# A change to a kernel

A Trainium2 kernel in Tile for eight cores. Each change is traced through the code before it is run; then its result is given, and at the end why.

## The inputs

From the reference program:

~~~python
kernel_name = 'mk_flamingo_gated_d1_seqx_r4_896e5e'
~~~

The reference program's inputs, by name, type and shape, before any split over the cores:

~~~text
x: bfloat16 [32, 256, 256]
ctx_1024: bfloat16 [32, 256, 256]
g_xattn: bfloat16 [1]
g_ffn: bfloat16 [1]
L0_xattn_Wq: bfloat16 [256, 256]
L0_xattn_bq: bfloat16 [256]
L0_xattn_Wk: bfloat16 [256, 256]
L0_xattn_bk: bfloat16 [256]
L0_xattn_Wv: bfloat16 [256, 256]
L0_xattn_bv: bfloat16 [256]
L0_xattn_Wo: bfloat16 [256, 256]
L0_xattn_bo: bfloat16 [256]
L0_ffn_w_gate: bfloat16 [768, 256]
L0_ffn_w_up: bfloat16 [768, 256]
L0_ffn_w_down: bfloat16 [256, 768]
~~~

## The kernel

This version passes the check below.

~~~python
import numpy as np
import ml_dtypes
import concourse.bass as bass
from concourse import mybir
from concourse.kernels.custom_comms.operand import get_peer_info
from concourse.libnrt import PhysicalAddress, logical_to_physical_core_id
F32 = mybir.dt.float32
BF = mybir.dt.bfloat16
I16 = mybir.dt.int16
U16 = mybir.dt.uint16
I8 = mybir.dt.int8
ALU = mybir.AluOpType
ACTF = mybir.ActivationFunctionType
AX = mybir.AxisListType
G8 = [list(range(8))]
W = 178
QMAX = 32767.0
def input_shard_spec():
    c = ("core_a", "core_b", "hbm")
    return {"x": (c, None, None), "ctx_1024": (c, None, None), "L0_ffn_w_gate": (c, None), "L0_ffn_w_up": (c, None), "L0_ffn_w_down": (None, c)}
def _consts():
    bf = ml_dtypes.bfloat16
    p = np.arange(128)
    ident = np.eye(128)
    perm = np.zeros((128, 128))
    perm[p, p ^ 8] = 1.0
    inv = 1.0 / 10000.0 ** (np.arange(0, 16, 2) / 16.0)
    f = np.arange(256)[:, None] * inv[None, :]
    emb = np.concatenate([f, f], -1)
    cos, sin = np.cos(emb).T, np.sin(emb).T
    sin = sin * np.where(np.arange(16) < 8, -1.0, 1.0)[:, None]
    cos, sin = np.tile(cos, (8, 1)), np.tile(sin, (8, 1))
    j = np.arange(W)
    m0 = (np.abs(p[:, None] - j[None]) <= 50)
    m1 = (np.abs(p[:, None] + 50 - j[None]) <= 50)
    mneg = np.where(np.concatenate([m0, m1], 1), 0.0, -240000.0)
    ones = np.zeros((128, 2, 32))
    ones[:, 0, :16] = 1
    ones[:, 1, 16:] = 1
    big = np.concatenate([ident, perm, cos, sin, mneg, ones.reshape(128, 64)], 1).astype(bf)
    me = ((p // 16) % 2 == 0)
    f32 = np.concatenate([ident, np.stack([me, ~me], 1)], 1).astype(np.float32)
    return np.ascontiguousarray(big), np.ascontiguousarray(f32)
def kernel(tc, ins, outs):
    nc = tc.nc
    V, S, P, T = nc.vector, nc.scalar, nc.gpsimd, nc.tensor
    out = outs[0]
    pid = nc.sync.partition_id()
    big_np, f32_np = _consts()
    cb_d = nc.inline_tensor(big_np, name="cbig")
    cf_d = nc.inline_tensor(f32_np, name="cf32")
    NB = big_np.shape[1]
    with tc.sbuf_pool(name="c", bufs=1) as cp, tc.sbuf_pool(name="w", bufs=3) as wp, tc.psum_pool(name="ps", bufs=1) as pp:
        n = [0]
        def bigps(dt=F32, cols=1024):
            n[0] += 1
            return pp.tile([128, cols], dt, name=f"b{n[0]}", tag="big", bufs=3)
        def sps(shape, dt=F32):
            n[0] += 1
            return pp.tile(shape, dt, name=f"s{n[0]}", tag="g", bufs=2)
        table = [None, None]
        def act(o, i, f, **kw):
            r = S.activation(o, i, f, **kw)
            tc.add_manual_dep(r.ins, table[0].ins.name, mybir.DependencyInfo(mybir.DependencyClass.NoSync, mybir.DependencyReason.DATA), reason="act table")
            table[1] = r
            return r
        def load_table(name):
            r = S.preload_act_table_set(name)
            if table[1] is not None:
                tc.add_manual_dep(r.ins, table[1].ins.name, mybir.DependencyInfo(mybir.DependencyClass.NoSync, mybir.DependencyReason.DATA), reason="act table")
            table[0] = r
        g2 = cp.tile([128, 2], BF, name="g2")
        xt = cp.tile([128, 8, 256], BF, name="xt")
        ct = cp.tile([128, 8, 256], BF, name="ct", tag="L2")
        wn = cp.tile([128, 4, 2, 256], BF, name="wn")
        cb = cp.tile([128, NB], BF, name="cb")
        cf = cp.tile([128, 130], F32, name="cf")
        b6 = cp.tile([6, 128], BF, name="b6")
        bo = cp.tile([128, 256], BF, name="bo")
        wff = cp.tile([128, 704], BF, name="wff")
        def lw(i, k):
            nc.scalar.dma_start(out=wn[:, i], in_=ins["L0_xattn_" + k].rearrange("(c p) f -> p c f", p=128))
        def lx(dst, k, h):
            nc.sync.dma_start(out=dst[:, 4 * h : 4 * h + 4], in_=ins[k][2 * h : 2 * h + 2].rearrange("b (h p) f -> p (b h) f", p=128))
        nc.sync.dma_start(out=cb[:], in_=cb_d[:, :])
        lw(0, "Wk")
        lx(ct, "ctx_1024", 0)
        lx(xt, "x", 0)
        lw(1, "Wq")
        for i, k in enumerate(("bk", "bq", "bv")):
            nc.gpsimd.dma_start(out=b6[2 * i : 2 * i + 2, :], in_=ins["L0_xattn_" + k].rearrange("(c p) -> c p", p=128))
        lw(2, "Wv")
        nc.sync.dma_start(out=cf[:], in_=cf_d[:, :])
        lx(ct, "ctx_1024", 1)
        lx(xt, "x", 1)
        lw(3, "Wo")
        load_table("natural_log_exp_and_others")
        vp = cp.tile([128, 8, 8, 2, 32], BF, name="vp", tag="L1")
        V.memset(vp[:], 0.0)
        V.memset(wff[96:128, 0:512], 0.0)
        for i, k in enumerate(("g_xattn", "g_ffn")):
            nc.gpsimd.dma_start(out=g2[:, i : i + 1], in_=ins[k][:].partition_broadcast(128))
        nc.gpsimd.dma_start(out=bo[:], in_=ins["L0_xattn_bo"][:].partition_broadcast(128))
        for i, k in enumerate(("w_gate", "w_up")):
            nc.gpsimd.dma_start(out=wff[0:96, i * 256 : i * 256 + 256], in_=ins["L0_ffn_" + k][:, :])
        nc.gpsimd.dma_start(out=wff[:, 512:704].rearrange("p (c f) -> p c f", f=96), in_=ins["L0_ffn_w_down"].rearrange("(c p) f -> p c f", p=128))
        ident, perm = cb[:, 0:128], cb[:, 128:256]
        tab = cb[:, 256:768].rearrange("p (v f) -> p v f", v=2)
        mneg = cb[:, 768 : 768 + 2 * W]
        ones2 = cb[:, 768 + 2 * W : 768 + 2 * W + 64].rearrange("p (a b) -> p a b", a=2)
        identf, me = cf[:, 0:128], cf[:, 128:130]
        onesf = cp.tile([1, 128], F32, name="onesf")
        V.memset(onesf[:], 1.0)
        wT = cp.tile([128, 4, 2, 2, 256], BF, name="wT")
        def wtrans(i, eng):
            nv = 2 if i < 2 else 1
            ps = sps([128, nv * 512], BF)
            for v in range(nv):
                for kc in range(2):
                    for oc in range(2):
                        o = v * 512 + kc * 256 + oc * 128
                        T.transpose(ps[:, o : o + 128], wn[:, i, oc, kc * 128 : kc * 128 + 128], perm if v else ident)
            eng(wT[:, i, 0:nv].rearrange("p v k f -> p (v k f)"), ps[:])
        cT = cp.tile([128, 2, 1024], BF, name="cT", tag="L4")
        xT = cp.tile([128, 2, 1024], BF, name="xT")
        def trans_half(src, dst, h, eng):
            ps = sps([128, 2, 512], BF)
            for kc in range(2):
                for t in range(4):
                    T.transpose(ps[:, kc, t * 128 : t * 128 + 128], src[:, 4 * h + t, kc * 128 : kc * 128 + 128], ident)
            eng(dst[:, :, h * 512 : h * 512 + 512], ps[:])
        def layernorm(src, dst, t0, nt):
            n[0] += 1
            st = cp.tile([128, nt, 6], F32, name=f"st{n[0]}")
            mv = cp.tile([128, nt, 2], F32, name=f"mv{n[0]}")
            rs = cp.tile([128, nt], F32, name=f"rs{n[0]}")
            for t in range(nt):
                V.bn_stats(st[:, t], src[:, t0 + t])
                V.bn_aggr(mv[:, t], st[:, t])
            V.tensor_scalar_add(rs[:], mv[:, :, 1], 1e-5)
            act(rs[:], rs[:], ACTF.Ln)
            act(rs[:], rs[:], ACTF.Exp, scale=-0.5)
            for t in range(nt):
                V.tensor_scalar(out=dst[:, t0 + t], in0=src[:, t0 + t], scalar1=mv[:, t, 0:1], scalar2=rs[:, t : t + 1], op0=ALU.subtract, op1=ALU.mult)
        xn = cp.tile([128, 8, 256], BF, name="xn", tag="L3")
        wtrans(0, S.copy)
        trans_half(ct, cT, 0, S.copy)
        layernorm(xt, xn, 0, 4)
        wtrans(1, V.tensor_copy)
        bps = sps([128, 6], BF)
        T.transpose(bps[:], b6[:], ident[0:6, 0:6])
        bcol = cp.tile([128, 6], BF, name="bcol")
        V.tensor_copy(bcol[:], bps[:])
        bps2 = sps([128, 8])
        T.matmul(bps2[:, 0:4], lhsT=ident, rhs=bcol[:, 0:4], start=True, stop=True)
        T.matmul(bps2[:, 4:8], lhsT=perm, rhs=bcol[:, 0:4], start=True, stop=True)
        bias = cp.tile([128, 2, 4], F32, name="bias")
        V.tensor_copy(bias[:].rearrange("p a b -> p (a b)"), bps2[:])
        kT = cp.tile([128, 2, 1024], BF, name="kT")
        kE = cp.tile([128, 2, 2, 1024], BF, name="kE", tag="L6")
        qT = cp.tile([128, 2, 1024], BF, name="qT")
        def qk(i, h, blk, on_act):
            src, dst = ((cT, kT), (xT, qT))[i]
            hs = slice(h * 512, h * 512 + 512)
            ps = bigps()
            for v in range(2):
                for kc in range(2):
                    T.matmul(ps[:, v * 512 : v * 512 + 512], lhsT=wT[:, i, v, kc, blk * 128 : blk * 128 + 128], rhs=src[:, kc, hs], start=kc == 0, stop=kc == 1)
            t = wp.tile([128, 2, 2, 256], BF, name="t", bufs=3)
            if on_act:
                kb = wp.tile([128, 2, 2, 256], BF, name="kb", bufs=3)
                for v in range(2):
                    act(kb[:, v], ps[:, v * 512 : v * 512 + 512].rearrange("p (a b) -> p a b", a=2), ACTF.Identity, bias=bias[:, v, i * 2 + blk : i * 2 + blk + 1])
                V.tensor_tensor(out=t[:], in0=kb[:], in1=tab.unsqueeze(2).to_broadcast([128, 2, 2, 256]), op=ALU.mult)
            else:
                for v in range(2):
                    V.scalar_tensor_tensor(out=t[:, v], in0=ps[:, v * 512 : v * 512 + 512].rearrange("p (a b) -> p a b", a=2), scalar=bias[:, v, i * 2 + blk : i * 2 + blk + 1], in1=tab[:, v].unsqueeze(1).to_broadcast([128, 2, 256]), op0=ALU.add, op1=ALU.mult)
            d = dst[:, blk, hs]
            V.tensor_add(d.rearrange("p (a b) -> p a b", a=2), t[:, 0], t[:, 1])
            if i == 0:
                for par in range(2):
                    V.tensor_scalar(out=kE[:, par, blk, hs], in0=d, scalar1=me[:, par : par + 1], scalar2=None, op0=ALU.mult)
        def vproj(t0):
            ps = sps([128, 2, 256])
            for t in range(2):
                for kc in range(2):
                    T.matmul(ps[:, t], lhsT=cT[:, kc, (t0 + t) * 128 : (t0 + t) * 128 + 128], rhs=wT[:, 2, 0, kc], start=kc == 0, stop=kc == 1)
            p5 = ps[:].rearrange("p t (a b d) -> p t a b d", b=2, d=16)
            for par in range(2):
                V.tensor_copy(vp[:, t0 : t0 + 2, :, par, par * 16 : par * 16 + 16], p5[:, :, :, par])
        oT = cp.tile([128, 2, 1024], BF, name="oT")
        pex = {}
        def scores(b, blk):
            for par in range(2):
                tiles = [bigps(), bigps()]
                for rg in range(4):
                    o = (rg % 2) * 512
                    T.matmul(tiles[rg // 2][:, o : o + 2 * W], lhsT=ident, rhs=mneg, start=True, stop=False, skip_group_check=True)
                for kt in range(2):
                    for rg in range(4):
                        o = (rg % 2) * 512 + kt * W
                        T.matmul(
                            tiles[rg // 2][:, o : o + W],
                            lhsT=kE[32 * rg : 32 * rg + 32, par, blk, b * 256 + kt * 128 : b * 256 + kt * 128 + 128],
                            rhs=qT[32 * rg : 32 * rg + 32, blk, b * 256 + kt * 78 : b * 256 + kt * 78 + W],
                            start=False, stop=kt == 1, skip_group_check=True,
                        )
                for rp in range(2):
                    e = wp.tile([128, 2, 2 * W], BF, name="e", bufs=10)
                    act(e[:], tiles[rp][:].rearrange("p (a b) -> p a b", a=2)[:, :, 0 : 2 * W], ACTF.Exp, scale=0.25)
                    pex[b, blk, par, rp] = e
        def pvs(b, blk):
            pv = sps([128, 512])
            for par in range(2):
                for kt in range(2):
                    for vd in range(2):
                        for rg in range(4):
                            T.matmul(
                                pv[32 * rg : 32 * rg + 32, vd * 256 + kt * 78 : vd * 256 + kt * 78 + W],
                                lhsT=ones2[:, par] if vd else vp[:, b * 2 + kt, blk * 4 + rg, par],
                                rhs=pex[b, blk, par, rg // 2][:, rg % 2, kt * W : kt * W + W],
                                start=(par == 0 and kt == 0 and vd == 0),
                                stop=(par == 1 and kt == 1 and vd == 1),
                                skip_group_check=True,
                                tile_position=(0, 32 * rg),
                            )
            ln = wp.tile([128, 256], F32, name="ln")
            act(ln[:], pv[:, 256:512], ACTF.Ln)
            act(ln[:], ln[:], ACTF.Exp, scale=-1.0)
            V.tensor_tensor(out=oT[:, blk, b * 256 : b * 256 + 256], in0=pv[:, 0:256], in1=ln[:], op=ALU.mult)
        xb = cp.tile([128, 8, 256], F32, name="xb")
        tbo = cp.tile([128, 256], F32, name="tbo")
        th = cp.tile([128, 2], F32, name="th")
        x1 = cp.tile([128, 8, 256], F32, name="x1")
        xn2 = cp.tile([128, 8, 256], BF, name="xn2")
        xnT = cp.tile([128, 2, 1024], BF, name="xnT")
        st1 = cp.tile([128, 4], F32, name="st1")
        def oproj(b):
            t = 2 * b
            ps = sps([128, 2, 256])
            for u in range(2):
                for blk in range(2):
                    T.matmul(ps[:, u], lhsT=oT[:, blk, (t + u) * 128 : (t + u) * 128 + 128], rhs=wT[:, 3, 0, blk], start=blk == 0, stop=blk == 1)
            V.scalar_tensor_tensor(out=x1[:, t : t + 2], in0=ps[:], scalar=th[:, 0:1], in1=xb[:, t : t + 2], op0=ALU.mult, op1=ALU.add)
            layernorm(x1, xn2, t, 2)
        def xtrans(b):
            t = 2 * b
            V.tensor_reduce(out=st1[:, b : b + 1], in_=xn2[:, t : t + 2].rearrange("p a b -> p (a b)"), axis=AX.X, op=ALU.max, apply_absolute_value=True)
            ps = sps([128, 2, 256], BF)
            for kc in range(2):
                for u in range(2):
                    T.transpose(ps[:, kc, u * 128 : u * 128 + 128], xn2[:, t + u, kc * 128 : kc * 128 + 128], ident)
            S.copy(xnT[:, :, b * 256 : b * 256 + 256], ps[:])
        qk(0, 0, 0, True)
        trans_half(xn, xT, 0, V.tensor_copy)
        qk(1, 0, 0, True)
        wtrans(2, S.copy)
        scores(0, 0)
        qk(0, 0, 1, True)
        qk(1, 0, 1, True)
        vproj(0)
        scores(0, 1)
        e2 = cp.tile([128, 2], F32, name="e2")
        V.tensor_scalar(out=e2[:], in0=g2[:], scalar1=2.0, scalar2=60.0, op0=ALU.mult, op1=ALU.min)
        act(e2[:], e2[:], ACTF.Exp)
        V.tensor_scalar_add(e2[:], e2[:], 1.0)
        V.reciprocal(e2[:], e2[:])
        V.tensor_scalar(out=th[:], in0=e2[:], scalar1=-2.0, scalar2=1.0, op0=ALU.mult, op1=ALU.add)
        pvs(0, 0)
        wtrans(3, V.tensor_copy)
        ps = sps([128, 256])
        for kc in range(2):
            T.matmul(ps[:], lhsT=bcol[:, 4 + kc : 5 + kc].to_broadcast([128, 128]), rhs=wT[:, 3, 0, kc], start=kc == 0, stop=kc == 1)
        V.tensor_tensor(out=tbo[:], in0=ps[:], in1=bo[:], op=ALU.add)
        V.tensor_scalar(out=tbo[:], in0=tbo[:], scalar1=th[:, 0:1], scalar2=None, op0=ALU.mult)
        P.tensor_tensor(out=xb[:], in0=xt[:], in1=tbo[:].unsqueeze(1).to_broadcast([128, 8, 256]), op=ALU.add)
        layernorm(xt, xn, 4, 4)
        trans_half(ct, cT, 1, V.tensor_copy)
        trans_half(xn, xT, 1, V.tensor_copy)
        vproj(2)
        scores(1, 0)
        pvs(0, 1)
        qk(0, 1, 0, False)
        qk(1, 1, 0, False)
        oproj(0)
        scores(1, 1)
        pvs(1, 0)
        xtrans(0)
        sblk = cp.tile([128, 22], F32, name="sblk")
        sinv = cp.tile([128, 22], F32, name="sinv")
        wq8 = cp.tile([128, 22, 32], I8, name="wq8")
        wdq = cp.tile([128, 704], BF, name="wdq")
        w3 = wff[:].rearrange("p (b k) -> p b k", k=32)
        V.tensor_reduce(out=sblk[:], in_=w3, axis=AX.X, op=ALU.max, apply_absolute_value=True)
        V.tensor_scalar(out=sblk[:], in0=sblk[:], scalar1=1.0 / 7.0, scalar2=1e-12, op0=ALU.mult, op1=ALU.max)
        V.reciprocal(sinv[:], sblk[:])
        V.tensor_tensor(out=wq8[:], in0=w3, in1=sinv[:].unsqueeze(2).to_broadcast([128, 22, 32]), op=ALU.mult)
        V.tensor_tensor(out=wdq[:].rearrange("p (b k) -> p b k", k=32), in0=wq8[:], in1=sblk[:].unsqueeze(2).to_broadcast([128, 22, 32]), op=ALU.mult)
        sgu_w = cp.tile([128, 4, 96], BF, name="sgu_w")
        sd_w = cp.tile([16, 1536], BF, name="sd_w")
        wgu = cp.tile([128, 4, 8, 96], BF, name="wgu")
        wdT = cp.tile([128, 6, 256], BF, name="wdT")
        ps = sps([128, 4, 96], BF)
        for i in range(4):
            T.transpose(ps[:, i], wdq[0:96, i * 128 : i * 128 + 128], ident[0:96, 0:96])
        V.tensor_copy(sgu_w[:], ps[:])
        for hf in range(2):
            ps = sps([16, 768], BF)
            for c in range(3):
                for oc in range(2):
                    o = 512 + oc * 96
                    T.transpose(ps[:, c * 256 + oc * 128 : c * 256 + oc * 128 + 128], wdq[:, o : o + 96].rearrange("p (j c) -> p c j", c=6)[:, 3 * hf + c], ident)
            V.tensor_copy(sd_w[:, hf * 768 : hf * 768 + 768], ps[:])
        wd2 = wdT[:].rearrange("p c f -> p (c f)")
        with tc.collective(replica_groups=G8, shared_outs=[wgu[:], wd2], sems=2) as cc:
            r1, r2 = cc.sems
            i1 = cc.remote_dma_broadcast_einops(wgu[:], sgu_w[:], remote_sem=r1, repeat="R p a f -> S p a R f")
            i2 = cc.remote_dma_broadcast_einops(wd2, sd_w[:], remote_sem=r2, repeat="R j f -> S (R j) f")
            cc.wait_inc(r1, i1, acquire=[wgu[:]])
            cc.wait_inc(r2, i2, acquire=[wd2])
        qk(0, 1, 1, False)
        qk(1, 1, 1, False)
        vproj(4)
        scores(2, 0)
        pvs(1, 1)
        oproj(1)
        scores(2, 1)
        pvs(2, 0)
        xtrans(1)
        vproj(6)
        scores(3, 0)
        pvs(2, 1)
        oproj(2)
        scores(3, 1)
        pvs(3, 0)
        xtrans(2)
        pvs(3, 1)
        oproj(3)
        load_table("exp_and_others")
        xtrans(3)
        def gmax(loc, k):
            nm = f"gm{n[0]}"
            n[0] += 1
            ev = cp.tile([128, 8, k], F32, name=nm + "e")
            lm = cp.tile([128, k], F32, name=nm + "l")
            with tc.collective(replica_groups=G8, shared_outs=[ev[:]], sems=1) as cc:
                (recv,) = cc.sems
                inc = cc.remote_dma_broadcast_einops(ev[:], loc[:], remote_sem=recv, repeat="R p f -> S p R f")
                cc.wait_inc(recv, inc, acquire=[ev[:]])
            V.tensor_reduce(out=lm[:], in_=ev[:].rearrange("p r k -> p k r"), axis=AX.X, op=ALU.max)
            row = cp.tile([1, k], F32, name=nm + "r")
            ps = sps([1, k, 128])
            for i in range(k):
                T.transpose(ps[:, i], lm[:, i : i + 1], identf)
            V.tensor_reduce(out=row[:], in_=ps[:], axis=AX.X, op=ALU.max)
            ps2 = sps([128, k])
            T.matmul(ps2[:], lhsT=onesf[:], rhs=row[:], start=True, stop=True)
            return ps2
        sc = lambda nm: cp.tile([128, 1], F32, name=nm)
        def ts(o, i, s1, s2, op0, op1):
            V.tensor_scalar(out=o[:], in0=i, scalar1=s1, scalar2=s2, op0=op0, op1=op1)
        def absmax(src, acc):
            ab = wp.tile([128, 1024], BF, name="ab", bufs=2)
            V.tensor_scalar(out=ab[:].bitcast(U16), in0=src.bitcast(U16), scalar1=0x7FFF, scalar2=None, op0=ALU.bitwise_and)
            V.tensor_scalar(out=ab[:], in0=ab[:], scalar1=1.0, scalar2=None, op0=ALU.mult, op1=ALU.max, accum_out=acc)
        def redmax(st, nm):
            l = sc(nm)
            V.tensor_reduce(out=l[:], in_=st, axis=AX.X, op=ALU.max)
            return l
        gx = gmax(redmax(st1[:], "l1"), 1)
        sx, isx = sc("sx"), sc("isx")
        ts(sx, gx[:], 1.0 / QMAX, 1e-12, ALU.mult, ALU.max)
        V.reciprocal(isx[:], sx[:])
        xi = cp.tile([128, 2, 1024], I16, name="xi", tag="L2")
        xq = cp.tile([128, 2, 1024], BF, name="xq", tag="L4")
        for h in range(2):
            hs = slice(h * 512, h * 512 + 512)
            V.tensor_scalar(out=xi[:, :, hs], in0=xnT[:, :, hs], scalar1=isx[:], scalar2=None, op0=ALU.mult)
            V.tensor_copy(xq[:, :, hs], xi[:, :, hs])
        gb = cp.tile([128, 2, 6, 1024], BF, name="gb", tag="L5")
        gq = gb[:, 0].bitcast(I16)
        uq = gb[:, 1].bitcast(I16)
        stm = [cp.tile([128, 6], F32, name=f"stm{i}") for i in range(4)]
        def project(i, c):
            ps = bigps()
            for kc in range(2):
                for h in range(2):
                    T.matmul(ps[:, h * 512 : h * 512 + 512], lhsT=wgu[:, i * 2 + kc].rearrange("p r f -> p (r f)").rearrange("p (m c) -> p c m", c=6)[:, c], rhs=xq[:, kc, h * 512 : h * 512 + 512], start=kc == 0, stop=kc == 1)
            S.copy(gb[:, i, c], ps[:])
        def scales(g, nm):
            s, inv, c = sc(nm + "s"), sc(nm + "i"), sc(nm + "c")
            ts(s, g[:], sx[:], 1.0 / QMAX, ALU.mult, ALU.mult)
            ts(s, s[:], 1e-12, None, ALU.max, ALU.bypass)
            V.reciprocal(inv[:], s[:])
            ts(c, inv[:], sx[:], None, ALU.mult, ALU.bypass)
            return s, c
        for c in range(6):
            project(0, c)
            absmax(gb[:, 0, c], stm[0][:, c : c + 1])
        gg = gmax(redmax(stm[0][:], "l2"), 1)
        for c in range(3):
            project(1, c)
            absmax(gb[:, 1, c], stm[1][:, c : c + 1])
        sg, cg = scales(gg, "g")
        hsg, fh = sc("hsg"), sc("fh")
        ts(hsg, sg[:], 0.5, None, ALU.mult, ALU.bypass)
        ts(fh, sg[:], 1.0 / 65536.0, None, ALU.mult, ALU.bypass)
        hb = cp.tile([128, 6, 1024], BF, name="hb", tag="L6")
        for c in range(6):
            V.tensor_scalar(out=gq[:, c], in0=gb[:, 0, c], scalar1=cg[:], scalar2=None, op0=ALU.mult)
            tt = wp.tile([128, 1024], F32, name="tt")
            act(tt[:], gq[:, c], ACTF.Tanh, scale=hsg[:])
            sq = wp.tile([128, 1024], U16, name="sq", bufs=2)
            P.tensor_scalar(out=sq[:], in0=tt[:], scalar1=32768.0, scalar2=32768.0, op0=ALU.mult, op1=ALU.add)
            V.tensor_tensor(out=hb[:, c], in0=gq[:, c], in1=sq[:], op=ALU.mult)
            absmax(hb[:, c], stm[2][:, c : c + 1])
            if c % 2 == 1:
                project(1, 3 + c // 2)
        gh = gmax(redmax(stm[2][:], "l3"), 1)
        for c in range(3, 6):
            absmax(gb[:, 1, c], stm[1][:, c : c + 1])
        gu = gmax(redmax(stm[1][:], "l4"), 1)
        sh, ish, ch = sc("sh"), sc("ish"), sc("ch")
        ts(sh, gh[:], fh[:], 1.0 / QMAX, ALU.mult, ALU.mult)
        ts(sh, sh[:], 1e-12, None, ALU.max, ALU.bypass)
        V.reciprocal(ish[:], sh[:])
        V.tensor_tensor(out=ch[:], in0=fh[:], in1=ish[:], op=ALU.mult)
        hq = hb[:].bitcast(I16)
        for c in range(6):
            V.tensor_scalar(out=hq[:, c], in0=hb[:, c], scalar1=ch[:], scalar2=None, op0=ALU.mult)
        su, cu = scales(gu, "u")
        pb = hb
        for c in range(6):
            if c % 2:
                P.tensor_scalar(out=uq[:, c], in0=gb[:, 1, c], scalar1=cu[:], scalar2=1.0, op0=ALU.mult, op1=ALU.mult)
            else:
                act(uq[:, c], gb[:, 1, c], ACTF.Identity, scale=cu[:])
        for c in range(6):
            V.tensor_tensor(out=pb[:, c], in0=hq[:, c], in1=uq[:, c], op=ALU.mult)
            absmax(pb[:, c], stm[3][:, c : c + 1])
        gp = gmax(redmax(stm[3][:], "l5"), 1)
        fp, so, iso, co, to = sc("fp"), sc("so"), sc("iso"), sc("co"), sc("to")
        V.tensor_tensor(out=fp[:], in0=sh[:], in1=su[:], op=ALU.mult)
        ts(so, gp[:], fp[:], 1.0 / QMAX, ALU.mult, ALU.mult)
        ts(so, so[:], 1e-12, None, ALU.max, ALU.bypass)
        V.reciprocal(iso[:], so[:])
        V.tensor_tensor(out=co[:], in0=fp[:], in1=iso[:], op=ALU.mult)
        V.tensor_tensor(out=to[:], in0=so[:], in1=th[:, 1:2], op=ALU.mult)
        oi = hb[:].bitcast(I16)
        oq = cp.tile([128, 6, 1024], BF, name="oq", tag="L1")
        res = cp.tile([128, 8, 256], BF, name="res", tag="L3")
        every = cp.tile([128, 4, 8, 2, 256], BF, name="every", tag="L5")
        for t in range(4):
            hs = slice(t * 256, t * 256 + 256)
            V.tensor_scalar(out=oi[:, :, hs], in0=pb[:, :, hs], scalar1=co[:], scalar2=None, op0=ALU.mult)
            V.tensor_copy(oq[:, 0:3, hs], oi[:, 0:3, hs])
            S.copy(oq[:, 3:6, hs], oi[:, 3:6, hs])
            ps = sps([128, 2, 256])
            for u in range(2):
                for c in range(6):
                    T.matmul(ps[:, u], lhsT=oq[:, c, (2 * t + u) * 128 : (2 * t + u) * 128 + 128], rhs=wdT[:, c], start=c == 0, stop=c == 5)
            V.scalar_tensor_tensor(out=res[:, 2 * t : 2 * t + 2], in0=ps[:], scalar=to[:], in1=x1[:, 2 * t : 2 * t + 2], op0=ALU.mult, op1=ALU.add)
        with tc.collective(replica_groups=G8, shared_outs=[every[:]], sems=4) as cc:
            for arm in tc.SwitchCoreId([mybir.EngineType.Pool], n=256):
                rank = arm.logical % 8
                phys = [PhysicalAddress.from_phys(logical_to_physical_core_id(arm.logical - rank + r, arm.node_id_4), node_id=arm.node_id_4) for r in range(8)]
                if rank:
                    info = get_peer_info(phys[rank], phys[0])
                    for t in range(4):
                        cc.remote_dma(every[:, t, rank], res[:, 2 * t : 2 * t + 2], remote_sem=cc.sems[t], pid=info.peer_pid, routing_id=info.peer_routing_id, dma_engine_mask=info.peer_dma_mask)
                else:
                    cc.wait_entry_barrier(synchronizes=[every[:]])
                    total = sum(get_peer_info(phys[r], phys[0]).peer_dma_mask.bit_count() for r in range(1, 8))
                    for t in range(4):
                        cc.wait_inc(cc.sems[t], total, acquire=[every[:, t]])
        with tc.If(pid == 0):
            for t in range(4):
                nc.sync.dma_start(out=out[t].rearrange("(h p) f -> p h f", p=128), in_=res[:, 2 * t : 2 * t + 2])
                for r in range(1, 8):
                    nc.sync.dma_start(out=out[r * 4 + t].rearrange("(h p) f -> p h f", p=128), in_=every[:, t, r])
~~~

## The check

Each version is built for the chip and then run in the instruction-level simulator with its race detector on. The run must end, and the outputs must be finite and agree with the reference within bounds. A version can fail by a data race, a semaphore race, a deadlock, NaN or inf, wrong values, a read of memory that it has not written, or a refusal by the build. The simulator fills memory that was never written with NaN and refuses most reads of bytes that still belong to an earlier tile. Tile gives a tile its slot at its first write; tiles of one tag take their slots in the order in which the code first writes them, while other ready work may be reordered; a deadlock over slots is found when the kernel is built. The race detector takes semaphore waits and drains, with what follows from them, as order. Queue order serves between TensorE's matmuls and transposes, except in the row-tile case below; on another engine it does not order a compute instruction's write after an earlier compute instruction's read, whatever the distance. It also counts as data races, when nothing orders them, two engines on one PSUM bank and 32-partition quadrant, reads included; two matmuls from different row tiles of one tiling mode into one bank and quadrant; and two Pool instructions in which different Q7 cores both read or both write the same 16 partitions, the cores being counted from each operand's start partition. A wait on an engine's compute instruction covers its earlier compute instructions. Most reads of SBUF or PSUM bytes last written under another tensor's name are refused, padding included.

## Change 1, to the kernel above

~~~diff
--- before.py
+++ after.py
@@ -394,48 +394,74 @@
             V.reciprocal(inv[:], s[:])
             ts(c, inv[:], sx[:], None, ALU.mult, ALU.bypass)
             return s, c
+        st2 = cp.tile([128, 2], F32, name="st2")
+        def signed(src, acc, op):
+            ab = wp.tile([128, 1024], BF, name="ab", bufs=2)
+            V.tensor_scalar(out=ab[:], in0=src, scalar1=1.0, scalar2=None, op0=ALU.mult, op1=op, accum_out=acc)
+        def ha_scale(g, c_src):
+            ts(sh, g[:], fh[:], 1.0 / QMAX, ALU.mult, ALU.mult)
+            ts(sh, sh[:], 1e-12, None, ALU.max, ALU.bypass)
+            V.reciprocal(ish[:], sh[:])
+            V.tensor_tensor(out=ch[:], in0=fh[:], in1=ish[:], op=ALU.mult)
         for c in range(6):
             project(0, c)
-            absmax(gb[:, 0, c], stm[0][:, c : c + 1])
-        gg = gmax(redmax(stm[0][:], "l2"), 1)
-        for c in range(3):
-            project(1, c)
-            absmax(gb[:, 1, c], stm[1][:, c : c + 1])
-        sg, cg = scales(gg, "g")
+            signed(gb[:, 0, c], stm[0][:, c : c + 1], ALU.max)
+            signed(gb[:, 0, c], stm[2][:, c : c + 1], ALU.min)
+        V.tensor_reduce(out=st2[:, 0:1], in_=stm[0][:], axis=AX.X, op=ALU.max)
+        V.tensor_reduce(out=st2[:, 1:2], in_=stm[2][:], axis=AX.X, op=ALU.min)
+        ts(st2[:, 1:2], st2[:, 1:2], -1.0, None, ALU.mult, ALU.bypass)
+        gg = gmax(st2, 2)
+        gm2, gmx = cp.tile([128, 2], F32, name="gm2"), sc("gmx")
+        V.tensor_copy(gm2[:], gg[:])
+        V.tensor_tensor(out=gmx[:], in0=gm2[:, 0:1], in1=gm2[:, 1:2], op=ALU.max)
+        sg, cg = scales(gmx, "g")
         hsg, fh = sc("hsg"), sc("fh")
         ts(hsg, sg[:], 0.5, None, ALU.mult, ALU.bypass)
         ts(fh, sg[:], 1.0 / 65536.0, None, ALU.mult, ALU.bypass)
+        qp, tp, sp_, hp, df = cp.tile([128, 1], I16, name="qp"), sc("tp"), cp.tile([128, 1], U16, name="sp_"), sc("hp"), sc("df")
+        ts(qp, gm2[:, 0:1], cg[:], None, ALU.mult, ALU.bypass)
+        act(tp[:], qp[:], ACTF.Tanh, scale=hsg[:])
+        ts(sp_, tp[:], 32768.0, 32768.0, ALU.mult, ALU.add)
+        V.tensor_tensor(out=hp[:], in0=qp[:], in1=sp_[:], op=ALU.mult)
+        sh, ish, ch, hm = sc("sh"), sc("ish"), sc("ch"), sc("hm")
+        V.tensor_copy(hm[:], hp[:])
+        ts(df, sg[:], 0.25, 0.279, ALU.mult, ALU.add)
+        flag = cp.tile([1, 1], mybir.dt.int32, name="flag")
+        dd = sc("dd")
+        ts(dd, hp[:], fh[:], df[:], ALU.mult, ALU.subtract)
+        V.tensor_scalar(out=flag[:], in0=dd[0:1, :], scalar1=0.0, scalar2=None, op0=ALU.is_lt)
         hb = cp.tile([128, 6, 1024], BF, name="hb", tag="L6")
+        def sigmoid_q(c, nm):
+            tt = wp.tile([128, 1024], F32, name="tt")
+            act(tt[:], gq[:, c], ACTF.Tanh, scale=hsg[:])
+            sq = wp.tile([128, 1024], U16, name="sq", bufs=3)
+            P.tensor_scalar(out=sq[:], in0=tt[:], scalar1=32768.0, scalar2=32768.0, op0=ALU.mult, op1=ALU.add)
+            return sq
+        for c in range(6):
+            project(1, c)
+            absmax(gb[:, 1, c], stm[1][:, c : c + 1])
         for c in range(6):
             V.tensor_scalar(out=gq[:, c], in0=gb[:, 0, c], scalar1=cg[:], scalar2=None, op0=ALU.mult)
-            tt = wp.tile([128, 1024], F32, name="tt")
-            act(tt[:], gq[:, c], ACTF.Tanh, scale=hsg[:])
-            sq = wp.tile([128, 1024], U16, name="sq", bufs=2)
-            P.tensor_scalar(out=sq[:], in0=tt[:], scalar1=32768.0, scalar2=32768.0, op0=ALU.mult, op1=ALU.add)
-            V.tensor_tensor(out=hb[:, c], in0=gq[:, c], in1=sq[:], op=ALU.mult)
-            absmax(hb[:, c], stm[2][:, c : c + 1])
-            if c % 2 == 1:
-                project(1, 3 + c // 2)
-        gh = gmax(redmax(stm[2][:], "l3"), 1)
-        for c in range(3, 6):
-            absmax(gb[:, 1, c], stm[1][:, c : c + 1])
+        pre = {c: sigmoid_q(c, "p") for c in range(2)}
         gu = gmax(redmax(stm[1][:], "l4"), 1)
-        sh, ish, ch = sc("sh"), sc("ish"), sc("ch")
-        ts(sh, gh[:], fh[:], 1.0 / QMAX, ALU.mult, ALU.mult)
-        ts(sh, sh[:], 1e-12, None, ALU.max, ALU.bypass)
-        V.reciprocal(ish[:], sh[:])
-        V.tensor_tensor(out=ch[:], in0=fh[:], in1=ish[:], op=ALU.mult)
+        su, cu = scales(gu, "u")
+        fv = nc.values_load(flag[0:1, 0:1], min_val=0, max_val=1)
+        with tc.If(fv > 0):
+            for c in range(6):
+                sq = sigmoid_q(c, "f")
+                V.tensor_tensor(out=hb[:, c], in0=gq[:, c], in1=sq[:], op=ALU.mult)
+                absmax(hb[:, c], stm[2][:, c : c + 1])
+            ghf = gmax(redmax(stm[2][:], "l3"), 1)
+            V.tensor_copy(hm[:], ghf[:])
+        ha_scale(hm, None)
+        pb = hb
         hq = hb[:].bitcast(I16)
         for c in range(6):
-            V.tensor_scalar(out=hq[:, c], in0=hb[:, c], scalar1=ch[:], scalar2=None, op0=ALU.mult)
-        su, cu = scales(gu, "u")
-        pb = hb
-        for c in range(6):
-            if c % 2:
-                P.tensor_scalar(out=uq[:, c], in0=gb[:, 1, c], scalar1=cu[:], scalar2=1.0, op0=ALU.mult, op1=ALU.mult)
-            else:
-                act(uq[:, c], gb[:, 1, c], ACTF.Identity, scale=cu[:])
-        for c in range(6):
+            sq = pre[c] if c in pre else sigmoid_q(c, "m")
+            gc = wp.tile([128, 1024], BF, name="gc", bufs=2)
+            act(gc[:], gq[:, c], ACTF.Identity, scale=ch[:])
+            P.tensor_scalar(out=uq[:, c], in0=gb[:, 1, c], scalar1=cu[:], scalar2=1.0, op0=ALU.mult, op1=ALU.mult)
+            V.tensor_tensor(out=hq[:, c], in0=gc[:], in1=sq[:], op=ALU.mult)
             V.tensor_tensor(out=pb[:, c], in0=hq[:, c], in1=uq[:, c], op=ALU.mult)
             absmax(pb[:, c], stm[3][:, c : c + 1])
         gp = gmax(redmax(stm[3][:], "l5"), 1)
~~~

### Trace

1. Inventory in diff order.
 - New `st2` [128,2] and `signed` (tag "ab", 2 slots), with an accumulator op of max or min; `ha_scale` is a closure over `sh, ish, ch, fh`.
 - The gate loop fills `stm[0]` (max) and `stm[2]` (min). `gmax(st2, 2)` replaces the k=1 call, and `gm2`, `gmx` come from its PSUM result.
 - A scalar path follows: `qp, tp, sp_, hp, df, dd, hm, flag`.
 - `sigmoid_q` uses tags "tt" (3 slots) and "sq" (2 becomes 3). All six `project(1, c)` move ahead, and `pre` holds two `sq` tiles.
 - `gu` and `scales(gu)` move ahead of a new `tc.If(fv > 0)`, which contains a loop and a collective.
 - The last loop uses a new tag "gc" (2 slots). `uq` is now all on Pool, and `hq` comes from `gc` times `sq`.

2. Are names bound before use? `ha_scale` is called after `sh, ish, ch, hm = ...` and `hsg, fh = ...`. `gq`, `uq` and `stm` stand earlier. The name `st2` could meet layernorm's `f"st{n[0]}"`. The counter is 1 after `wtrans(0)` and 2 after `trans_half`, and the first layernorm makes it 3, so the first such name is st3. No collision.

3. Does the k=2 reduction hold? `ev` is [128,8,2], and `"p r k -> p k r"` reduces to `lm` [128,2]. `ps` [1,2,128] F32 is 1024 bytes, one bank. Transposes i=0 and i=1 fill columns 0-127 and 128-255 and accumulate nothing. `row` [1,2] and a K=1 matmul give [128,2]. Column 1 was negated by `ts(st2[:, 1:2], ..., -1.0, ...)`, so the global max of -min results. `gmx` reads `gm2` in SBUF, not two PSUM inputs. Correct.

4. Scalar path. `qp` is I16, `tp` F32, `sp_` U16, `hp` F32. The full-width code already uses these input dtype mixes in `act(tt[:], gq[:, c], ...)` and the `sq` multiply. Pointer scalars `fh`, `df`, `cg` are all F32. `flag` is int32 [1,1], written from `dd[0:1, :]` on partition 0. Every byte read has a writer: `hp` before `hm`, `dd` before `flag`.

5. Is the shortcut for max |h| sound? h is the gate times its sigmoid. For positive input it rises, and for negative input its magnitude stays below 0.279. The flag is 1 when `hp*fh < 0.25*sg + 0.279`, in which case the full scan runs. Otherwise the largest positive gate sets the maximum. `gq` still uses the scale of the larger side, `gmx`. The shortcut holds.

6. Arithmetic of the new product. Old: BF(gq*sq) times ch. New: BF(gq*ch) times sq. Each rounds once to bf16, relative error at most about 2^-9. Can the top element pass 32767? `ch` is about 32767/hp, so the exact top is 32767 and rounding `gc` up can reach about 32831 before the I16 write. The old maximum was taken over rounded `hb`, so it could not exceed. With saturation that element is clipped back to 32767, about its exact value. The Trainium skill does not say what the I16 conversion does out of range. A saturating conversion is harmless; this point stays open.

7. "sq" slots. `pre` writes p0 and p1, occupying two of three, and they are read only in the last loop after the If. Inside the If, f0 takes the third slot. f1 to f5 need a slot again; does f1 wait for p0, which is read after the If? Slots come from a free pool, so f1 waits for f0, whose only reader is the `hb` multiply in the same iteration. In the last loop c=0 frees p0, c=1 frees p1, and c=2 has the third. With two slots f0 would have had none; three closes it.

8. "tt" tiles end at the Pool `sq` write: no cycle. "ab" lives within one function call, and "gc" within one trip. PSUM: "big" is 3×2 banks and "g" 2×1, eight as before. `gg` is drained by the `gm2` copy and `gu` by `scales(gu, "u")` before the If, so the collective's `ps` and `ps2` inside find both slots.

9. `hb` has tag L6, shared with `kE`. Its first write now stands inside the If, while `hq[:, c]` writes the same tile after it. `kE`'s readers are the matmuls of `scores`, all earlier. On the path that skips, nothing reads `hb` before `hq[:, c]` writes it. `hm` is written unconditionally, so it is defined on both paths. Tile owns the waits across the branch; how it merges them is not printed.

10. Collective inside the If. Do all eight cores agree? `flag` derives from `gg` and `sx`, both products of 8-rank reductions over the same gathered bytes, so all take the same branch; no core is left waiting for a peer. Whether the builder admits `tc.collective` within `tc.If` is not shown. `values_load` without an engine list must supply the engines used inside; its body is not printed either.

11. In-place writes. `uq[:, c]` overwrites `gb[:, 1, c]` on Pool, after `absmax(gb[:, 1, c])` has read it; the same tile means a tracked dependency. `gq[:, c]` is written once, before `pre`, and read by the branch and by `gc`. `pb[:, c]` over `hq[:, c]` is equal width, elementwise. `stm[2]` is reused for the full scan after its min was reduced.

12. Space per partition, 32-byte padding. Eleven 4096s are 45056; L1 and L6 add 24576; `wT, xb, x1` 24576; L5 32768; `wgu, wdT, sd_w` 12288. Sum 139264. Constants and weights 9536: 148800. Small tiles including the new ones about 3500: 152300. "w": t 6144, kb 6144, e 14400, ln 3072, ab 4096, tt 12288, sq 6144, gc 4096 = 56384. Total about 208700, below about 212,800 (about 208 KiB) by about 4.1 KB. In bytes, the small tiles: layernorm 832; `g2, bcol, bias, th, st1, e2` 192; `sblk, sinv` 192; `stm` 128; five gmax at 96 plus 32 for k=2, 512; at most 42 scalars at 32, 1344. That is 3200, hence 208384. It fits.

13. Act tables: Tanh and Identity run after `load_table("exp_and_others")`; tanh is in that set, cheap functions are in every set, and no later load follows.

14. Weighing. No certain fault appears on the printed lines. The riskiest new access is the collective under `tc.If`, agreed on all cores because `flag` comes from `gg`; its admissibility by the builder is the main residue. The three "sq" slots close the deadlock suspicion, and out-of-range I16 conversion is a smaller residue. The forecast is a pass, with a build refusal next.

Verdict before the run: it passes the check (chance of passing: 57 in 100).

### Result

The version deadlocked.

~~~text
concourse.bass_interp.DeadlockException: Deadlock detected!
Tile sq_1376 (needed by I-1373, BassTileConditionalBlock from kernel.py::449) is waiting for a slot of tag 'sq' (without tag= or offset=, a tile's tag is its name) of pool 'w' (bufs=3); only 2 of that tag's slots are held (by sq_1331, sq_1335), but this control-flow block can't start until as many are free as its body uses.
If the tiles on a line above must be live at the same time, raise bufs= for their tag or give some of them another tag.
Core 0, ins I-1438, InstTensorScalarPtr from kernel.py::361 deadlocked waiting for instruction I-1437, InstTensorCopy from kernel.py::455 to complete in instruction I-1438
Core 0, ins I-1439, InstTensorScalarPtr from kernel.py::361 deadlocked waiting for instruction I-1438, InstTensorScalarPtr from kernel.py::361 to complete in instruction I-1439
Core 0, ins I-1440, InstReciprocal from kernel.py::404 deadlocked waiting for instruction I-1439, InstTensorScalarPtr from kernel.py::361 to complete in instruction I-1440
Core 0, ins I-1441, InstTensorTensor from kernel.py::405 deadlocked waiting for instruction I-1440, InstReciprocal from kernel.py::404 to complete in instruction I-1441
Core 0, ins I-1443, InstActivation from kernel.py::63 deadlocked waiting for instruction I-1441, InstTensorTensor from kernel.py::405 to complete in instruction I-1443
Core 0, ins I-1445, InstTensorTensor from kernel.py::464 deadlocked waiting for instruction I-1443, InstActivation from kernel.py::63 to complete in instruction I-1445
Core 0, ins I-1445, InstTensorTensor from kernel.py::464 deadlocked waiting for instruction I-1378, InstTensorTensor from kernel.py::452 to complete in instruction I-1445
Core 0, ins I-1445, InstTensorTensor from kernel.py::464 deadlocked waiting for instruction I-1380, InstTensorScalarPtr from kernel.py::364 to complete in instruction I-1445
[cut]
~~~

## Trying a fix

The message says that the block I-1373 (`kernel.py::449`, `tc.If(fv > 0)`) needs `sq_1376` and cannot start until as many "sq" slots are free as its body uses. `pre` holds two of the three, `sq_1331` and `sq_1335`, and their readers stand in the last loop, behind the block. One slot is free. The body writes six `sq` tiles, so it asks for more than one at entry; step 7 handed that one out tile by tile. I-1438 and the rest only wait behind the block's I-1437 copy; the list is cut. The line at fault is `pre = {...}` sharing its tag with the body. A repair can give the body slots that no tile live across it holds. Tag "gc" has two 2048-byte slots, first needed after the block. "tt", "ab" and "g" hold nothing across it.

~~~diff
--- before.py
+++ after.py
@@ -435,5 +435,5 @@
             tt = wp.tile([128, 1024], F32, name="tt")
             act(tt[:], gq[:, c], ACTF.Tanh, scale=hsg[:])
-            sq = wp.tile([128, 1024], U16, name="sq", bufs=3)
+            sq = wp.tile([128, 1024], U16, name="sq", tag="gc" if nm == "f" else "sq", bufs=2 if nm == "f" else 3)
             P.tensor_scalar(out=sq[:], in0=tt[:], scalar1=32768.0, scalar2=32768.0, op0=ALU.mult, op1=ALU.add)
             return sq
~~~

The body's six tiles now rotate through two "gc" slots, both free at entry and free again before `gc` is written; "sq" serves only `pre` and the last loop. Both tile kinds take 2048 bytes, so the space total stays. What the deadlock may have hidden is the collective and the first write of `hb` under the branch, the loaded flag, and the I16 write of a product that can reach about 32831. Those leave the outcome near even. Chance of passing: 56 in 100.

The patched version passed the check.

The run confirms that the body, given tag "gc", can start while `pre` holds two "sq" slots; it was not run on a chip. The patch cures the fault for the check. It gives up no part of the change, only the third slot for the body's `sq` tiles. "I-1438 and the rest only wait behind the block's I-1437 copy" is too narrow: I-1445 also waits for I-1378 and I-1380.

## Why change 1 failed

The message states the deciding rule: a control-flow block cannot start until as many slots of a tag are free as its body uses. Waiting cannot free the two held slots, because the `hq` multiplies that read them need `ch`, which depends on `hm` from the block. Before the change there was no block here, and each `sq` tile was read in the trip that wrote it.

On a chip. The build stops while the instructions are being ordered, so no program exists and nothing reaches a chip.

The trace in hindsight. The forecast was wrong at step 7. It came to the right place and asked whether the branch's `sq` tiles could get slots, then closed it with "f1 waits for f0". That treats the body as loose instructions which take and return slots one at a time, although the block's slot demand has to be met before it starts. Step 14 repeated the error when it said that the three `sq` slots close the deadlock suspicion.

What showed it in the code: `pre` is written before `tc.If` and read after it, under the same tag as `sigmoid_q(c, "f")` inside.

Step 8 did look at both slots of tag `g` before the block, but the same test was not applied to `sq`. The sum in step 12 recounts correctly. The builder's admission of a collective under `tc.If`, left open in step 10, is settled by the patched version's pass. The I16 range question left open in step 6 also stands in the patched version, which passed the check.

To carry over. When tiles are written before a `tc.If` and read only after it, count the slots of their tag against the block's whole need at its start. That need can be smaller than the number of tiles the body writes: in the patched version the body's six tiles rotate through the two "gc" slots. If the block writes the same tag and those later reads depend on the block, the slots the body uses must be free beside the held ones.
